# A change to a kernel

A Trainium2 kernel in raw Bass. Each change is traced through the code before it is run; then its result is given, and at the end why.

## The inputs

From the reference program:

~~~python
kernel_name = 'mk_vit_tower_d1_tok_img768_r4_a41bc5'
~~~

The reference program's inputs, by name, type and shape:

~~~text
x: float32 [16, 3, 96, 96]
L0_tok_conv_w: float32 [192, 3, 16, 16]
L0_tok_conv_b: float32 [192]
L0_tok_pos_table: float32 [1024, 192]
L0_attn_w_in: float32 [576, 192]
L0_attn_w_out: float32 [192, 192]
L0_ffn_Wg: float32 [128, 192]
L0_ffn_e_bias: float32 [128]
L0_ffn_W_gate_up: float32 [128, 192, 928]
L0_ffn_W_down: float32 [128, 464, 192]
L0_ffn_Wsg: float32 [192, 928]
L0_ffn_Wsu: float32 [192, 928]
L0_ffn_Wsd: float32 [928, 192]
~~~

## The kernel

This version passes the check below. Parts that the changes do not touch are left out, as marked.

~~~python
from contextlib import ExitStack
import numpy as np
import concourse.bass as bass
from concourse import mybir
F32 = mybir.dt.float32
BF16 = mybir.dt.bfloat16
I32 = mybir.dt.int32
U32 = mybir.dt.uint32
ALU = mybir.AluOpType
ACT = mybir.ActivationFunctionType
AX = mybir.AxisListType
RMAX = bass.bass_isa.ReduceOp.max
IMAGES, CHANNELS, SIDE, PATCH = 16, 3, 96, 16
GRID = SIDE // PATCH
SEQ = GRID * GRID
TOKENS = IMAGES * SEQ
PIXELS = CHANNELS * PATCH * PATCH
PIX_CHUNKS = PIXELS // 128
D = 192
HALF = D // 2
TABLE_SIDE = 32
TT = 96
NT = TOKENS // TT
HEADS, HD = 12, 16
HEADS_HALF = HEADS // 2
PAIRS = IMAGES // 2
SLOT = 64
ROW = HEADS * SEQ
REP = 3
GROUPS = HEADS // REP
E, TOPK, CAP, INNER = 128, 6, 192, 464
WIDE = 2 * INNER
DOWN_FULL = 3
DOWN_REST = INNER - DOWN_FULL * 128
KEPT_MAX = TOKENS * TOPK
XROWS = KEPT_MAX + TT
XCOLS = D + 2
ITEMS_MAX = E + KEPT_MAX // (TT + 1)
PASSES_MAX = ITEMS_MAX // 2 + 1
STEPS, LAG = 2 * NT, 2
RANKS_STEP, TABLES_STEP = 4, 6
MIXED_STEPS = 7
TABLE = ITEMS_MAX + 7
RING = 4
NOWHERE = 65536.0
ROUTE_SCALE = 2.5
MAGIC = 12582912.0
QMAX = 127.0
TINY = 1e-8
EPS = 1e-5
C_IDENT = 0
C_BEFORE = 128
C_ONES = 256
C_POS = 384
C_COUNT = C_POS + TOKENS
C_HEADK = C_COUNT + TABLE
C_HEADV = C_HEADK + HEADS_HALF * SEQ
C_INDEX = C_HEADV + D
C_END = C_INDEX + 3
# ... lines 60 to 78 left out
def table_steps():
    edges = np.arange(1.0 / TABLE_SIDE, 1.0, 1.0 / TABLE_SIDE, dtype=np.float32)
    at = np.arange(0.0, 1.0 - 1e-6, 1.0 / GRID, dtype=np.float32)
    return [int(v) for v in np.searchsorted(edges, at, side="right")]
def vit_tower(nc, patches, conv_w, conv_b, pos_table, w_in, w_out, w_gate, e_bias,
              w_gate_up, w_down, ws_gate, ws_up, ws_down, consts, out):
    steps = table_steps()
    x_rows = nc.dram_tensor("x_rows", [XROWS, XCOLS], F32).ap()
    sums = [nc.dram_tensor(name, [TOKENS + TT, D], F32).ap() for name in ("sums_even", "sums_odd")]
    with ExitStack() as ctx:
        def sem(name):
            return ctx.enter_context(nc.semaphore(name))
        def keep(name, shape, dt=F32):
            return ctx.enter_context(nc.sbuf_tensor(name, shape, dt))
        cst = keep("cst", [128, C_END])
        ident = cst[:, C_IDENT:C_IDENT + 128]
        before = cst[:, C_BEFORE:C_BEFORE + 128]
        ones = cst[:, C_ONES:C_ONES + 128]
        count = cst[:, C_COUNT:C_COUNT + TABLE]
# ... lines 98 to 113 left out
        ps = ctx.enter_context(nc.psum_tensor("ps", [128, 8, 512], F32))
        def bank_b(i, n):
            return ps[:, i, 0:n // 2].bitcast(BF16)
        with ExitStack() as part:
            def attn(name, shape, dt=F32):
                return part.enter_context(nc.sbuf_tensor(name, shape, dt))
# ... lines 120 to 150 left out
        def moe(name, shape, dt=F32):
            return ctx.enter_context(nc.sbuf_tensor(name, shape, dt))
        z2 = moe("z2", [TT, NT, D])
        z2T = moe("z2T", [HALF, 2, TOKENS])
        sig = moe("sig", [TT, NT, E])
        choice = moe("choice", [TT, NT, E])
        top = moe("top", [TT, NT, 8])
        topi = moe("topi", [TT, NT, 8], U32)
        topf = moe("topf", [TT, NT, 8])
        eq = moe("eq", [TT, NT, TOPK, E], BF16)
        mask = moe("mask", [TT, NT, E], BF16)
        place = moe("place", [TT, NT, E])
        late = moe("late", [TT, NT, E])
        pick = moe("pick", [TT, TOPK, E])
        weight = moe("weight", [TT, NT, TOPK])
        dest = moe("dest", [TT, NT, TOPK])
        dest_i = moe("dest_i", [TT, NT, TOPK], I32)
        wsum = moe("wsum", [TT, 3, NT])
        pairs = moe("pairs", [TT, NT, TOPK, XCOLS])
        ecol = moe("ecol", [128, 16])
        ecol_b = moe("ecol_b", [128, 4], BF16)
        kept_b = moe("kept_b", [128, TT], BF16)
# ... lines 173 to 175 left out
        limit = moe("limit", [TT, TABLE + 1])
# ... lines 177 to 188 left out
        sh_g = moe("sh_g", [TT, LAG, INNER])
        sh_u = moe("sh_u", [TT, LAG, INNER])
        sh_i = moe("sh_i", [TT, LAG, INNER])
# ... lines 192 to 195 left out
        def col(i, p=128):
            return sc[0:p, i:i + 1]
# ... lines 198 to 219 left out
        z2_ready, z2T_done, z2T_ready = sem("z2_ready"), sem("z2T_done"), sem("z2T_ready")
        logits_done, sig_ready = sem("logits_done"), sem("sig_ready")
        mask_ready, rank_done, kept_ready, base_done = sem("mask_ready"), sem("rank_done"), sem("kept_ready"), sem("base_done")
        tiles_ready, start_done, hot_ready, table_done = sem("tiles_ready"), sem("start_done"), sem("hot_ready"), sem("table_done")
        tables_ready, pairs_ready, scattered = sem("tables_ready"), sem("pairs_ready"), sem("scattered")
        place_ready, zcopy_ready = sem("place_ready"), sem("zcopy_ready")
        sh_gu_done, sh_silu, sh_u_ready, sh_in_ready = sem("sh_gu_done"), sem("sh_silu"), sem("sh_u_ready"), sem("sh_in_ready")
        sh_T_done, sh_T_ready, sh_y_done, sh_y_ready = sem("sh_T_done"), sem("sh_T_ready"), sem("sh_y_done"), sem("sh_y_ready")
        sums_ready, sums_stored = sem("sums_ready"), sem("sums_stored")
        gu_loaded, d_loaded, rest_loaded, weights_ready = sem("gu_loaded"), sem("d_loaded"), sem("rest_loaded"), sem("weights_ready")
        def both(name):
            return [sem(name + "_even"), sem(name + "_odd")]
# ... lines 232 to 237 left out
        last_loaded, last_added = both("last_loaded"), sem("last_added")
        dve_chain = sem("dve_chain")
        stored = sem("stored")
        block = ctx.enter_context(nc.Block())
        @block.sync
        def _(sp):
            sp.dma_start(cw[:], conv_w).then_inc(ld_conv, 16)
            for i in range(2):
                half = slice(i * TOKENS // 2, (i + 1) * TOKENS // 2)
                sp.dma_start(xp[:, :, half], patches[:, :, half]).then_inc(ld_pix[i], 16)
            sp.dma_start(wi[:], w_in).then_inc(ld_wi, 16)
            sp.dma_start(wo[:], w_out).then_inc(ld_wo, 16)
            for i in range(2):
                part = slice(i * INNER, (i + 1) * INNER)
                sp.dma_start(sh_gu[:, i, :, 0:INNER], ws_gate[:, part].rearrange("(c p) n -> p c n", p=HALF)).then_inc(ld_shared, 16)
                sp.dma_start(sh_gu[:, i, :, INNER:WIDE], ws_up[:, part].rearrange("(c p) n -> p c n", p=HALF)).then_inc(ld_shared, 16)
                full = ws_down[i * INNER:i * INNER + DOWN_FULL * 128, :]
                sp.dma_start(sh_d[:, i, 0:DOWN_FULL, :], full.rearrange("(c p) n -> p c n", p=128)).then_inc(ld_shared, 16)
                sp.dma_start(sh_d[0:DOWN_REST, i, DOWN_FULL, :], ws_down[i * INNER + DOWN_FULL * 128:(i + 1) * INNER, :]).then_inc(ld_shared, 16)
            sp.wait_ge(tables_ready, 1)
            sp.wait_ge(rows_zeroed, 16)
            n_used = sp.value_load(tab[0:1, 4, 1:2], min_val=1, max_val=E)
            with sp.Fori(0, n_used) as i:
                expert = sp.value_load(tab[0:1, 2, bass.ds(i, 1)], min_val=0, max_val=E - 1)
                free_at = sp.value_load(tab[0:1, 3, bass.ds(i, 1)], min_val=1, max_val=ITEMS_MAX + 2)
                sp.wait_ge(yy_done, free_at)
                sp.nop()
                slot = (i + 1) % RING
                sp.dma_start(r_gu[:, bass.ds(slot, 1), :].rearrange("p a (c n) -> p (a c) n", c=2),
                             w_gate_up[bass.ds(expert, 1)].rearrange("a (c p) n -> p (a c) n", p=HALF)).then_inc(gu_loaded, 16)
                sp.dma_start(r_d[:, bass.ds(slot, 1), 0:DOWN_FULL * D].rearrange("p a (c n) -> p (a c) n", n=D),
                             w_down[bass.ds(expert, 1), 0:DOWN_FULL * 128, :].rearrange("a (c p) n -> p (a c) n", p=128)).then_inc(d_loaded, 16)
                sp.dma_start(r_d[0:DOWN_REST, bass.ds(slot, 1), DOWN_FULL * D:(DOWN_FULL + 1) * D].rearrange("p a n -> p (a n)"),
                             w_down[bass.ds(expert, 1), DOWN_FULL * 128:INNER, :].rearrange("a p n -> p (a n)")).then_inc(rest_loaded, 16)
                sp.wait_ge(d_loaded, 16 * i + 16)
                sp.wait_ge(rest_loaded, 16 * i + 16)
                sp.wait_ge(gu_loaded, 16 * i + 16)
                sp.sem_inc(weights_ready, 1)
            passes = sp.value_load(tab[0:1, 4, 2:3], min_val=1, max_val=PASSES_MAX)
            for j in range(2):
                sp.wait_ge(y_added[j], 16 * passes + 16)
                sp.sem_inc(weights_ready, 1)
                sp.dma_start(last[:, j, :, :], sums[j][0:TOKENS, :].rearrange("(t p) d -> p t d", p=TT)).then_inc(last_loaded[j], 16)
            sp.wait_ge(last_added, 1)
            sp.wait_ge(x_loaded[1], 16 * passes + 16)
            sp.sem_inc(weights_ready, 1)
            sp.dma_start(out.rearrange("(t p) d -> p t d", p=TT), last[:, 0, :, :]).then_inc(stored, 16)
            sp.wait_ge(stored, 16)
        @block.gpsimd
        def _(pool):
# ... lines 288 to 293 left out
            def all_max(first, width=1):
                n[0] += 1
                pool.wait_ge(amax, n[0])
                pool.partition_all_reduce(gm[:, first:first + width], am[:, first:first + width], 128, RMAX).then_inc(gmax, 1)
            all_max(0)
            all_max(1)
            all_max(2)
            for kc in range(2):
                pool.wait_ge(zT_ready, 2 * kc + 2)
                pool.tensor_copy(z_rep[:, kc, :, :].rearrange("p b (a k) -> p b a k", a=REP),
                                 zT[:, kc, :].rearrange("p (b k) -> p b k", b=IMAGES).unsqueeze(2).to_broadcast([HALF, IMAGES, REP, SEQ])).then_inc(zrep_ready, 1)
            all_max(3, 3)
            all_max(6)
# ... lines 307 to 311 left out
            pool.dma_start(x_rows.rearrange("(a p) c -> p a c", p=TT),
                           zrow[:, :].unsqueeze(1).to_broadcast([TT, XROWS // TT, XCOLS])).then_inc(rows_zeroed, 16)
            pool.dma_start(sums[0][TOKENS:TOKENS + TT, :], zrow[:, 0:D]).then_inc(y_added[0], 16)
            pool.dma_start(sums[1].rearrange("(a p) d -> p a d", p=TT),
                           zrow[:, 0:D].unsqueeze(1).to_broadcast([TT, NT + 1, D])).then_inc(y_added[1], 16)
            def shared_product(n):
                pool.wait_ge(sh_silu, n + 1)
                pool.wait_ge(sh_u_ready, n + 1)
                if n >= LAG:
                    pool.wait_ge(sh_T_done, n - LAG + 1)
                pool.tensor_tensor(sh_i[:, n % LAG, :], sh_g[:, n % LAG, :], sh_u[:, n % LAG, :], ALU.mult).then_inc(sh_in_ready, 1)
            pool.wait_ge(z2_ready, 1)
            for k in range(TOPK):
                pool.tensor_copy(pairs[:, :, k, 0:D], z2[:, :, :]).then_inc(zcopy_ready, 1)
                shared_product(k)
            for n in range(TOPK, MIXED_STEPS):
                shared_product(n)
            pool.wait_ge(rows_zeroed, 16)
            pool.wait_ge(zcopy_ready, TOPK)
            mixed = MIXED_STEPS
            for i in range(NT):
                pool.wait_ge(pairs_ready, i + 1)
                for k in range(TOPK):
                    pool.indirect_dma_start(x_rows[:, :], bass.IndirectOffsetOnAxis(dest_i[:, i, k:k + 1], 0),
                                            pairs[:, i, k, :], None, bounds_check=XROWS - 1, oob_is_err=False).then_inc(scattered, 16)
                    if k % 3 == 2 and mixed < STEPS:
                        shared_product(mixed)
                        mixed += 1
            pool.wait_ge(tables_ready, 1)
            pool.wait_ge(sums_stored, 16)
            passes = pool.value_load(tab[0:1, 4, 2:3], min_val=1, max_val=PASSES_MAX)
            last_row = pool.to_reg(TOKENS + TT - 1)
            with pool.Fori(0, passes) as i:
                now = pool.snap(i + 1)
                soon = pool.snap(i + 2)
                for j in range(2):
# ... lines 348 to 351 left out
                    pool.indirect_dma_start(sums[q][:, :], bass.IndirectOffsetOnAxis(goal[:, q:q + 1], 0), yrow[:, q, :], None,
                                            bounds_check=last_row, compute_op=ALU.add).then_inc(y_added[q], 16)
        @block.scalar
        def _(act):
            act.dma_start(cst[:], consts).then_inc(ld_const, 16)
            for i in range(GRID):
                for a in range(2):
                    first = steps[i] * TABLE_SIDE + steps[3 * a]
                    step = steps[1] - steps[0]
                    act.dma_start(pos[GRID * i + 3 * a:GRID * i + 3 * a + 3, :],
                                  pos_table[first:first + 2 * step + 1:step, :]).then_inc(ld_pos, 16)
            act.dma_start(pos[SEQ:SEQ + 1, :], conv_b).then_inc(ld_pos, 16)
            act.dma_start(wg[:], w_gate).then_inc(ld_wg, 16)
# ... lines 365 to 411 left out
            for p in range(PAIRS):
                act.wait_ge(cT_done, p + 1)
                act.activation(cT[:, :, 2 * p * SEQ:2 * (p + 1) * SEQ].rearrange("p c (i q) -> p c i q", i=2),
                               bank_b(p % 4, 256)[0:HALF, :].rearrange("p (c i q) -> p c i q", c=2, i=2)[:, :, :, 0:SEQ],
                               ACT.Copy).then_inc(cT_ready, 1)
            act.wait_ge(scaled, 8)
            for i in range(3):
# ... lines 419 to 428 left out
            for g in range(4):
                kc, half = g // 2, g % 2
                act.wait_ge(z2T_done, g + 1)
                act.activation(z2T[:, kc, half * 288:(half + 1) * 288], ps[0:HALF, g, 0:288], ACT.Copy).then_inc(z2T_ready, 1)
            for i in range(2):
                n = 4 if i == 0 else 2
                act.wait_ge(logits_done, i + 1)
                act.activation(sig[:, 4 * i:4 * i + n, :], ps[0:TT, 4 + i, 0:n * E].rearrange("p (a c) -> p a c", a=n), ACT.Sigmoid).then_inc(sig_ready, 1)
            for n in range(STEPS + LAG):
                m = n - LAG
                if n < STEPS:
                    act.wait_ge(sh_gu_done, 2 * n + 1)
                    if m >= 0:
                        act.wait_ge(sh_in_ready, m + 1)
                    act.activation(sh_g[:, n % LAG, :], ps[0:TT, 0, 0:INNER], ACT.Silu).then_inc(sh_silu, 1)
                if m >= 0:
                    act.wait_ge(sh_T_done, m + 1)
                    if m >= 1:
                        act.wait_ge(sh_y_done, m)
                    act.activation(sh_iT[:, 0:DOWN_FULL, :], ps[:, 2, 0:DOWN_FULL * TT].rearrange("p (a c) -> p a c", c=TT), ACT.Copy).then_inc(sh_T_ready, 1)
                    act.activation(sh_iT[0:DOWN_REST, DOWN_FULL, :], ps[0:DOWN_REST, 2, DOWN_FULL * TT:(DOWN_FULL + 1) * TT], ACT.Copy).then_inc(sh_T_ready, 1)
                if n < STEPS:
                    act.wait_ge(sh_gu_done, 2 * n + 2)
                    act.activation(sh_u[:, n % LAG, :], ps[0:TT, 1, 0:INNER], ACT.Copy).then_inc(sh_u_ready, 1)
                if m >= 0 and m % 2:
                    act.wait_ge(sh_y_done, m + 1)
                    act.activation(sh_y[:, m // 2, :], ps[0:TT, 3, 0:D], ACT.Copy).then_inc(sh_y_ready, 1)
            act.wait_ge(sums_ready, 1)
            act.dma_start(sums[0][0:TOKENS, :].rearrange("(t p) d -> p t d", p=TT), sh_y[:, :, :]).then_inc(sums_stored, 16)
            act.wait_ge(tables_ready, 1)
            act.wait_ge(scattered, 16 * NT * TOPK)
            passes = act.value_load(tab[0:1, 4, 2:3], min_val=1, max_val=PASSES_MAX)
            for j in range(2):
                row_j = act.value_load(tab[0:1, 1, j:j + 1], min_val=0, max_val=KEPT_MAX)
                act.dma_start(xt[:, j, :], x_rows[bass.ds(row_j, TT), :]).then_inc((first_x, x_loaded[1])[j], 16)
            act.wait_ge(first_xT, 1)
            act.activation(xT[:, :, :], ps[0:HALF, 4, 0:2 * TT].rearrange("p (a c) -> p a c", a=2), ACT.Copy).then_inc(xT_ready[0], 1)
            act.sem_inc(silu_ready[1], 1)
            with act.Fori(0, passes) as i:
                now = act.snap(i + 1)
                for j in range(2):
                    next_row = act.value_load(tab[0:1, 1, bass.ds(2 * i + (j + 2), 1)], min_val=0, max_val=KEPT_MAX)
                    act.wait_ge(g_done[j], now)
                    act.wait_ge(inner_ready[1 - j], now)
                    act.activation(silu_g[:], ps[0:TT, 0, 0:INNER], ACT.Silu).then_inc(silu_ready[j], 1)
                    act.wait_ge(noted[j], now)
                    act.nop()
                    act.dma_start(xt[:, j, :], x_rows[bass.ds(next_row, TT), :]).then_inc(x_loaded[j], 16)
                    act.wait_ge(xT_done[1 - j], now)
                    act.activation(xT[:, :, :], ps[0:HALF, 4, 0:2 * TT].rearrange("p (a c) -> p a c", a=2), ACT.Copy).then_inc(xT_ready[1 - j], 1)
        @block.tensor
        def _(pe):
# ... lines 481 to 492 left out
            def turned(src, first_bank, ready, done):
                pe.wait_ge(ready, 1)
                for g in range(4):
                    kc, half = g // 2, g % 2
                    for j in range(3):
                        mm = pe.transpose(ps[0:HALF, first_bank + g, j * TT:(j + 1) * TT],
                                          src[:, 3 * half + j, kc * HALF:(kc + 1) * HALF], ident[0:TT, 0:TT])
                    mm.then_inc(done, 1)
# ... lines 501 to 584 left out
            def shared_gate_up(n, up):
                t, half = n // 2, n % 2
                if n >= 1:
                    pe.wait_ge((sh_silu, sh_u_ready)[up], n)
                for kc in range(2):
                    mm = pe.matmul(ps[0:TT, up, 0:INNER], z2T[:, kc, t * TT:(t + 1) * TT],
                                   sh_gu[:, half, kc, up * INNER:(up + 1) * INNER], start=(kc == 0), stop=(kc == 1))
                mm.then_inc(sh_gu_done, 1)
            def shared_turn(n):
                pe.wait_ge(sh_in_ready, n + 1)
                for c in range(DOWN_FULL + 1):
                    rows = 128 if c < DOWN_FULL else DOWN_REST
                    mm = pe.transpose(ps[0:rows, 2, c * TT:(c + 1) * TT], sh_i[:, n % LAG, c * 128:c * 128 + rows], ident[0:TT, 0:TT])
                mm.then_inc(sh_T_done, 1)
            def shared_down(n):
                t, half = n // 2, n % 2
                pe.wait_ge(sh_T_ready, 2 * n + 2)
                if half == 0 and t >= 1:
                    pe.wait_ge(sh_y_ready, t)
                for c in range(DOWN_FULL + 1):
                    rows = 128 if c < DOWN_FULL else DOWN_REST
                    mm = pe.matmul(ps[0:TT, 3, 0:D], sh_iT[0:rows, c, :], sh_d[0:rows, half, c, :],
                                   start=(half == 0 and c == 0), stop=(half == 1 and c == DOWN_FULL))
                mm.then_inc(sh_y_done, 1)
            def ranks():
                for t in range(NT):
                    pe.wait_ge(mask_ready, t + 1)
                    for j in range(t):
                        pe.matmul(ps[0:TT, 6 + t // 4, (t % 4) * E:(t % 4 + 1) * E], ones_b[0:TT, 0:TT], mask[:, j, :], start=(j == 0), stop=False)
                    pe.matmul(ps[0:TT, 6 + t // 4, (t % 4) * E:(t % 4 + 1) * E], before_b[0:TT, 0:TT], mask[:, t, :], start=(t == 0), stop=True)
                pe.wait_ge(sig_ready, 2)
                for t in range(NT):
                    mm = pe.matmul(ps[:, 5, 0:1], mask[:, t, :], ones_b[0:TT, 0:1], start=(t == 0), stop=(t == NT - 1))
                mm.then_inc(rank_done, 1)
            def bases():
                pe.wait_ge(kept_ready, 1)
                pe.matmul(ps[0:TT, 5, 128:256], kept_b[:, :], before_b[:, :], start=True, stop=True)
                pe.matmul(ps[:, 5, 256:260], before_b[:, :], ecol_b[:, :], start=True, stop=True).then_inc(base_done, 1)
            def tables():
                pe.wait_ge(hot_ready, 1)
                for dst, value in ((ps[0:1, 4, 0:TABLE], 0), (ps[0:1, 5, 0:TABLE], 1)):
                    for second in range(2):
                        pe.matmul(dst, ecol[:, 8 + 4 * second + value:9 + 4 * second + value], oh[:, second, :],
                                  start=(second == 0), stop=(second == 1))
                pe.matmul(ps[0:1, 5, 256:256 + TABLE], ecol[:, 10:11], oh[:, 2, :], start=True, stop=True)
                pe.matmul(ps[0:1, 4, 256:256 + TABLE], ecol[:, 11:12], oh[:, 3, :], start=True, stop=True)
                pe.matmul(ps[0:1, 6, 0:2], ones[:, 0:1], ecol[:, 4:6], start=True, stop=True)
                pe.matmul(ps[0:TT, 7, 0:TABLE], lim_col[:, 0, :], oh[:, 0, :], start=True, stop=False)
                pe.matmul(ps[0:TT, 7, 0:TABLE], lim_col[:, 1, :], oh[:, 1, :], start=False, stop=True).then_inc(table_done, 1)
# ... lines 634 to 653 left out
            def turn_x(j, done):
                for kc in range(2):
                    mm = pe.transpose(ps[0:HALF, 4, kc * TT:(kc + 1) * TT], xt[:, j, kc * HALF:(kc + 1) * HALF], ident[0:TT, 0:TT])
                mm.then_inc(done, 1)
# ... lines 658 to 698 left out
        def _(dve):
            chain = [0]
            def link(ins):
                chain[0] += 1
                ins.then_inc(dve_chain, 1)
                dve.wait_ge(dve_chain, chain[0])
            scales = [0]
            def scale(first, unit, size, inverse, n):
                scales[0] += 1
                dve.wait_ge(gmax, n)
                if unit is None:
                    link(dve.tensor_scalar(col(T0), gm[:, first:first + 1], TINY, None, ALU.max))
                else:
                    link(dve.tensor_scalar(col(T0), gm[:, first:first + 1], col(unit), TINY, ALU.mult, ALU.max))
                link(dve.tensor_scalar(col(size), col(T0), 1.0 / QMAX, None, ALU.mult))
                link(dve.reciprocal(col(inverse), col(size)))
                if unit is not None:
                    link(dve.tensor_tensor(col(inverse), col(inverse), col(unit), ALU.mult))
            def root(var, std, t1, t2, n):
                dve.wait_ge(std_ready, n)
                link(dve.reciprocal(t1, std))
                link(dve.tensor_tensor(t2, var, t1, ALU.mult))
                link(dve.tensor_tensor(t1, t2, std, ALU.add))
                link(dve.tensor_scalar(t2, t1, 0.5, None, ALU.mult))
                link(dve.reciprocal(t2, t2))
# ... lines 724 to 741 left out
            def layer_norm(dst, ready, n):
                for t in range(NT):
                    ins = dve.bn_stats(stat[:, t, :], h[:, t, :])
                link(ins)
                for t in range(NT):
                    ins = dve.bn_aggr(mv[:, t, :], stat[:, t, :])
                link(ins)
                dve.tensor_scalar(nrm[:, 0, :], mv[:, :, 1], EPS, None, ALU.add).then_inc(var_ready, 1)
                root(nrm[:, 0, :], nrm[:, 1, :], nrm[:, 2, :], nrm[:, 3, :], n)
                for t in range(NT):
                    ins = dve.tensor_scalar(dst[:, t, :], h[:, t, :], mv[:, t, 0:1], nrm[:, 3, t:t + 1], ALU.subtract, ALU.mult)
                ins.then_inc(ready, 1)
# ... lines 754 to 828 left out
            dve.wait_ge(z_shift, 1)
            dve.tensor_scalar(zq, zq, MAGIC, col(Z_S, TT), ALU.subtract, ALU.mult).then_inc(zq_ready, 1)
            for i in range(3):
                dve.wait_ge(y_done, i + 1)
                ins = dve.tensor_reduce(row[0:TT, 1, i:i + 1], ps[0:TT, 4 + i, 0:2 * D], AX.X, ALU.max, apply_absolute_value=True)
            link(ins)
            dve.tensor_reduce(am[0:TT, 9:10], row[0:TT, 1, 0:3], AX.X, ALU.max).then_inc(amax, 1)
            scale(9, Y_U, Y_S, Y_I, 8)
            dve.sem_inc(scaled, 1)
            dve.wait_ge(y_shift, 3)
            link(dve.tensor_scalar(y_t, y_t, MAGIC, col(Y_S, TT), ALU.subtract, ALU.mult))
            dve.wait_ge(zq_ready, 1)
            dve.tensor_tensor(r, y_t, zq, ALU.add).then_inc(r_ready, 1)
            dve.wait_ge(mean_done, 1)
            link(dve.tensor_scalar(bn[:, 0, :], ps[0:TT, 7, 0:D], 1.0 / TOKENS, None, ALU.mult))
            dve.wait_ge(r_ready, 1)
            dve.tensor_tensor(cen, r, bn[:, 0, :].unsqueeze(1).to_broadcast([TT, NT, D]), ALU.subtract).then_inc(sq_ready, 1)
            dve.wait_ge(sq_done, 1)
            dve.tensor_scalar(bn[:, 0, :], ps[0:TT, 7, D:2 * D], 1.0 / TOKENS, EPS, ALU.mult, ALU.add).then_inc(var_ready, 1)
            root(bn[:, 0, :], bn[:, 1, :], bn2[:, 0, :], bn2[:, 1, :], 2)
            link(dve.tensor_tensor(cen, cen, bn2[:, 1, :].unsqueeze(1).to_broadcast([TT, NT, D]), ALU.mult))
            dve.tensor_reduce(am[0:TT, 10:11], cen, AX.XY, ALU.max, apply_absolute_value=True).then_inc(amax, 1)
            scale(10, None, R_S, R_I, 9)
            dve.sem_inc(scaled, 1)
            dve.wait_ge(rn_shift, 1)
            link(dve.tensor_scalar(y_t, cen, MAGIC, col(R_S, TT), ALU.subtract, ALU.mult))
            link(dve.tensor_tensor(h[:], h[:], y_t, ALU.add))
            layer_norm(z2, z2_ready, 3)
            dve.wait_ge(ld_wg, 32)
            for i in range(2):
                n = 4 if i == 0 else 2
                dve.wait_ge(sig_ready, i + 1)
                link(dve.tensor_tensor(choice[:, 4 * i:4 * i + n, :], sig[:, 4 * i:4 * i + n, :],
                                       bias[:].unsqueeze(1).to_broadcast([TT, n, E]), ALU.add))
                for t in range(4 * i, 4 * i + n):
                    link(dve.max(top[:, t, :], choice[:, t, :]))
                    link(dve.max_index(topi[:, t, :], top[:, t, :], choice[:, t, :]))
                    link(dve.tensor_copy(topf[:, t, :], topi[:, t, :]))
                    link(dve.tensor_tensor(eq[:, t, :, :], count[0:TT, 0:E].unsqueeze(1).to_broadcast([TT, TOPK, E]),
                                           topf[:, t, 0:TOPK].unsqueeze(2).to_broadcast([TT, TOPK, E]), ALU.is_equal))
                    dve.tensor_reduce(late[:, t, :], eq[:, t, :, :].rearrange("p k e -> p e k"), AX.X, ALU.add).then_inc(place_ready, 1)
                    dve.wait_ge(place_ready, t + 1)
                    dve.tensor_copy(mask[:, t, :], late[:, t, :]).then_inc(mask_ready, 1)
            dve.wait_ge(rank_done, 1)
            link(dve.tensor_scalar(ecol[:, 0:1], ps[:, 5, 0:1], float(CAP), None, ALU.min))
            link(dve.tensor_scalar(ecol[:, 1:2], ecol[:, 0:1], 0.0, None, ALU.is_gt))
            link(dve.tensor_scalar(ecol[:, 2:3], ecol[:, 0:1], float(TT), None, ALU.is_gt))
            link(dve.tensor_tensor(ecol[:, 3:4], ecol[:, 1:2], ecol[:, 2:3], ALU.add))
            dve.tensor_copy(ecol_b[:, :], ecol[:, 0:4])
            dve.tensor_copy(kept_b[:, :], ecol[:, 0:1].to_broadcast([128, TT])).then_inc(kept_ready, 1)
            for t in range(NT):
                link(dve.tensor_tensor(pick[:], eq[:, t, :, :], sig[:, t, :].unsqueeze(1).to_broadcast([TT, TOPK, E]), ALU.mult))
                link(dve.tensor_reduce(weight[:, t, :], pick[:], AX.X, ALU.add))
                if t == 0:
                    dve.wait_ge(base_done, 1)
                    dve.tensor_copy(ecol[:, 4:5], ecol[:, 3:4])
                    dve.tensor_copy(ecol[:, 5:6], ecol[:, 1:2])
                    link(dve.tensor_copy(limit[:, 0:E], ps[0:TT, 5, 128:128 + E]))
                    for i in range(2):
                        n = 4 if i == 0 else 2
                        rank = ps[0:TT, 6 + i, 0:n * E].rearrange("p (a e) -> p a e", a=n)
                        link(dve.tensor_scalar(late[:, 4 * i:4 * i + n, :], rank, float(CAP), NOWHERE, ALU.is_ge, ALU.mult))
                        link(dve.tensor_tensor(place[:, 4 * i:4 * i + n, :], rank, late[:, 4 * i:4 * i + n, :], ALU.add))
                    link(dve.tensor_tensor(place[:], place[:], limit[:, 0:E].unsqueeze(1).to_broadcast([TT, NT, E]), ALU.add))
                link(dve.tensor_tensor(pick[:], eq[:, t, :, :], place[:, t, :].unsqueeze(1).to_broadcast([TT, TOPK, E]), ALU.mult))
                link(dve.tensor_reduce(dest[:, t, :], pick[:], AX.X, ALU.add))
                link(dve.tensor_reduce(wsum[:, 0, t:t + 1], weight[:, t, :], AX.X, ALU.add))
                link(dve.tensor_scalar(wsum[:, 1, t:t + 1], wsum[:, 0, t:t + 1], 1e-20, None, ALU.add))
                link(dve.reciprocal(wsum[:, 2, t:t + 1], wsum[:, 1, t:t + 1]))
                dve.tensor_scalar(pairs[:, t, :, D], weight[:, t, :], wsum[:, 2, t:t + 1], ROUTE_SCALE, ALU.mult, ALU.mult)
                dve.tensor_scalar(pairs[:, t, :, D + 1], cst[0:TT, C_INDEX:C_INDEX + 1].to_broadcast([TT, TOPK]), float(t * TT), None, ALU.add)
                dve.tensor_copy(dest_i[:, t, :], dest[:, t, :]).then_inc(pairs_ready, 1)
                if t == 0:
                    dve.tensor_copy(ecol[:, 8:9], ps[:, 5, 257:258])
                    dve.tensor_copy(ecol[:, 12:13], ps[:, 5, 257:258])
                    dve.tensor_copy(ecol[:, 9:10], ps[:, 5, 256:257])
                    dve.tensor_copy(ecol[:, 10:11], cst[:, C_INDEX:C_INDEX + 1])
                    dve.tensor_scalar(ecol[:, 13:14], ps[:, 5, 256:257], float(TT), None, ALU.add)
                    link(dve.tensor_copy(ecol[:, 6:7], ps[:, 5, 259:260]))
                    link(dve.tensor_scalar(ecol[:, 7:8], ecol[:, 6:7], 1.0, None, ALU.add))
                    dve.tensor_tensor(ecol[:, 11:12], ecol[:, 7:8], ecol[:, 3:4], ALU.add)
                    link(dve.tensor_scalar(ecol[:, 14:15], ecol[:, 8:9], float(RING), None, ALU.add))
                    link(dve.tensor_scalar(ecol[:, 15:16], ecol[:, 0:1], float(TT), None, ALU.subtract))
                    for j, (at, on) in enumerate(((6, 1), (7, 2), (8, 1), (14, 1))):
                        dve.tensor_scalar(oh[:, j, :], count, ecol[:, at:at + 1], ecol[:, on:on + 1], ALU.is_equal, ALU.mult)
                    dve.tensor_copy(lim_col[:, 0, :], ecol[:, 0:1].to_broadcast([128, TT]))
                    dve.tensor_copy(lim_col[:, 1, :], ecol[:, 15:16].to_broadcast([128, TT])).then_inc(hot_ready, 1)
            dve.wait_ge(table_done, 1)
            dve.memset(tab[:, 4, :], 0)
            dve.memset(tab[:, 5, 0:1], 1)
            link(dve.tensor_scalar(ecol[0:1, 5:6], ps[0:1, 6, 0:1], 0.5, -0.25, ALU.mult, ALU.add))
# ... lines 920 to 927 left out
            dve.tensor_copy(tab[:, 4, 2:3], ecol[0:1, 5:6])
            dve.tensor_copy(limit[:, 1:TABLE + 1], ps[0:TT, 7, 0:TABLE]).then_inc(tables_ready, 1)
            dve.wait_ge(sh_y_ready, NT)
            dve.tensor_tensor(sh_y[:], sh_y[:], h[:], ALU.add).then_inc(sums_ready, 1)
            dve.wait_ge(sh_T_ready, 2 * STEPS)
            dve.memset(ps[:, 2, 0:(DOWN_FULL + 1) * TT], 0.0).then_inc(bank_zeroed, 1)
            link(dve.memset(cur[:, 1, :], 0.0))
# ... lines 935 to 971 left out
_NAMES = ["patches", "conv_w", "conv_b", "pos_table", "w_in", "w_out", "w_gate", "e_bias",
          "w_gate_up", "w_down", "ws_gate", "ws_up", "ws_down", "consts"]
def kernel(x, L0_tok_conv_w, L0_tok_conv_b, L0_tok_pos_table, L0_attn_w_in, L0_attn_w_out, L0_ffn_Wg,
# ... lines 975 to 977 left out
    def halves(w):
        return np.ascontiguousarray(np.asarray(w).T.reshape(2, HALF, -1).transpose(1, 0, 2))
    x = np.asarray(x).reshape(IMAGES, CHANNELS, GRID, PATCH, GRID, PATCH).transpose(1, 3, 5, 0, 2, 4)
    values = [
        np.ascontiguousarray(x.reshape(128, PIX_CHUNKS, TOKENS)),
        np.ascontiguousarray(np.asarray(L0_tok_conv_w).reshape(D, PIXELS).T.reshape(128, PIX_CHUNKS, D)),
        np.asarray(L0_tok_conv_b).reshape(1, D),
        np.asarray(L0_tok_pos_table),
        halves(L0_attn_w_in), halves(L0_attn_w_out), halves(L0_ffn_Wg),
# ... lines 987 to 991 left out
    for name, a in zip(_NAMES, values):
        arrays[f"in_{name}"] = np.ascontiguousarray(a)
        args.append(nc.dram_tensor(f"in_{name}", a.shape, mybir.dt.from_np(a.dtype), kind="ExternalInput").ap())
    out = nc.dram_tensor("out_h", (IMAGES, SEQ, D), F32, kind="ExternalOutput").ap()
# ... lines 996 to 999 left out
~~~

## The check

Each version is built for the chip and then run in the instruction-level simulator with its race detector on. The run must end, and the outputs must be finite and agree with the reference within bounds. A version can fail by a data race, a semaphore race, a deadlock, NaN or inf, wrong values, a read of memory that it has not written, or a refusal by the build. The simulator fills memory that was never written with NaN and refuses most reads of bytes that still belong to an earlier tile.

## Change 1, to the kernel above

~~~diff
--- before.py
+++ after.py
@@ -39,7 +39,7 @@
 PASSES_MAX = ITEMS_MAX // 2 + 1
 STEPS, LAG = 2 * NT, 2
 RANKS_STEP, TABLES_STEP = 4, 6
-MIXED_STEPS = 7
+POOL_STEPS = 7
 TABLE = ITEMS_MAX + 7
 RING = 4
 NOWHERE = 65536.0
@@ -157,11 +157,13 @@
         top = moe("top", [TT, NT, 8])
         topi = moe("topi", [TT, NT, 8], U32)
         topf = moe("topf", [TT, NT, 8])
+        count_b = moe("count_b", [TT, E], BF16)
+        topb = moe("topb", [TT, NT, TOPK], BF16)
         eq = moe("eq", [TT, NT, TOPK, E], BF16)
         mask = moe("mask", [TT, NT, E], BF16)
         place = moe("place", [TT, NT, E])
         late = moe("late", [TT, NT, E])
-        pick = moe("pick", [TT, TOPK, E])
+        pick = moe("pick", [TT, 2, TOPK, E])
         weight = moe("weight", [TT, NT, TOPK])
         dest = moe("dest", [TT, NT, TOPK])
         dest_i = moe("dest_i", [TT, NT, TOPK], I32)
@@ -320,23 +322,15 @@
                 if n >= LAG:
                     pool.wait_ge(sh_T_done, n - LAG + 1)
                 pool.tensor_tensor(sh_i[:, n % LAG, :], sh_g[:, n % LAG, :], sh_u[:, n % LAG, :], ALU.mult).then_inc(sh_in_ready, 1)
-            pool.wait_ge(z2_ready, 1)
-            for k in range(TOPK):
-                pool.tensor_copy(pairs[:, :, k, 0:D], z2[:, :, :]).then_inc(zcopy_ready, 1)
-                shared_product(k)
-            for n in range(TOPK, MIXED_STEPS):
+            for n in range(POOL_STEPS):
                 shared_product(n)
             pool.wait_ge(rows_zeroed, 16)
             pool.wait_ge(zcopy_ready, TOPK)
-            mixed = MIXED_STEPS
             for i in range(NT):
                 pool.wait_ge(pairs_ready, i + 1)
                 for k in range(TOPK):
                     pool.indirect_dma_start(x_rows[:, :], bass.IndirectOffsetOnAxis(dest_i[:, i, k:k + 1], 0),
                                             pairs[:, i, k, :], None, bounds_check=XROWS - 1, oob_is_err=False).then_inc(scattered, 16)
-                    if k % 3 == 2 and mixed < STEPS:
-                        shared_product(mixed)
-                        mixed += 1
             pool.wait_ge(tables_ready, 1)
             pool.wait_ge(sums_stored, 16)
             passes = pool.value_load(tab[0:1, 4, 2:3], min_val=1, max_val=PASSES_MAX)
@@ -447,9 +441,11 @@
                         act.wait_ge(sh_y_done, m)
                     act.activation(sh_iT[:, 0:DOWN_FULL, :], ps[:, 2, 0:DOWN_FULL * TT].rearrange("p (a c) -> p a c", c=TT), ACT.Copy).then_inc(sh_T_ready, 1)
                     act.activation(sh_iT[0:DOWN_REST, DOWN_FULL, :], ps[0:DOWN_REST, 2, DOWN_FULL * TT:(DOWN_FULL + 1) * TT], ACT.Copy).then_inc(sh_T_ready, 1)
-                if n < STEPS:
+                if n < POOL_STEPS:
                     act.wait_ge(sh_gu_done, 2 * n + 2)
                     act.activation(sh_u[:, n % LAG, :], ps[0:TT, 1, 0:INNER], ACT.Copy).then_inc(sh_u_ready, 1)
+                if n < TOPK:
+                    act.activation(pairs[:, :, n, 0:D], z2[:, :, :], ACT.Copy).then_inc(zcopy_ready, 1)
                 if m >= 0 and m % 2:
                     act.wait_ge(sh_y_done, m + 1)
                     act.activation(sh_y[:, m // 2, :], ps[0:TT, 3, 0:D], ACT.Copy).then_inc(sh_y_ready, 1)
@@ -585,7 +581,10 @@
             def shared_gate_up(n, up):
                 t, half = n // 2, n % 2
                 if n >= 1:
-                    pe.wait_ge((sh_silu, sh_u_ready)[up], n)
+                    if up:
+                        pe.wait_ge(sh_u_ready if n <= POOL_STEPS else sh_in_ready, n)
+                    else:
+                        pe.wait_ge(sh_silu, n)
                 for kc in range(2):
                     mm = pe.matmul(ps[0:TT, up, 0:INNER], z2T[:, kc, t * TT:(t + 1) * TT],
                                    sh_gu[:, half, kc, up * INNER:(up + 1) * INNER], start=(kc == 0), stop=(kc == 1))
@@ -854,51 +853,71 @@
             link(dve.tensor_scalar(y_t, cen, MAGIC, col(R_S, TT), ALU.subtract, ALU.mult))
             link(dve.tensor_tensor(h[:], h[:], y_t, ALU.add))
             layer_norm(z2, z2_ready, 3)
+            def shared_product(n):
+                dve.wait_ge(sh_silu, n + 1)
+                dve.wait_ge(sh_gu_done, 2 * n + 2)
+                dve.wait_ge(sh_T_done, n - LAG + 1)
+                dve.tensor_tensor(sh_i[:, n % LAG, :], sh_g[:, n % LAG, :], ps[0:TT, 1, 0:INNER], ALU.mult).then_inc(sh_in_ready, 1)
             dve.wait_ge(ld_wg, 32)
+            dve.tensor_copy(count_b[:], count[0:TT, 0:E])
             for i in range(2):
-                n = 4 if i == 0 else 2
+                first, n = (0, 4) if i == 0 else (4, 2)
+                tiles = range(first, first + n)
+                some = slice(first, first + n)
                 dve.wait_ge(sig_ready, i + 1)
-                link(dve.tensor_tensor(choice[:, 4 * i:4 * i + n, :], sig[:, 4 * i:4 * i + n, :],
+                link(dve.tensor_tensor(choice[:, some, :], sig[:, some, :],
                                        bias[:].unsqueeze(1).to_broadcast([TT, n, E]), ALU.add))
-                for t in range(4 * i, 4 * i + n):
-                    link(dve.max(top[:, t, :], choice[:, t, :]))
-                    link(dve.max_index(topi[:, t, :], top[:, t, :], choice[:, t, :]))
-                    link(dve.tensor_copy(topf[:, t, :], topi[:, t, :]))
-                    link(dve.tensor_tensor(eq[:, t, :, :], count[0:TT, 0:E].unsqueeze(1).to_broadcast([TT, TOPK, E]),
-                                           topf[:, t, 0:TOPK].unsqueeze(2).to_broadcast([TT, TOPK, E]), ALU.is_equal))
+                for t in tiles:
+                    ins = dve.max(top[:, t, :], choice[:, t, :])
+                link(ins)
+                for t in tiles:
+                    ins = dve.max_index(topi[:, t, :], top[:, t, :], choice[:, t, :])
+                link(ins)
+                link(dve.tensor_copy(topb[:, some, :], topi[:, some, 0:TOPK]))
+                for t in tiles:
+                    link(dve.tensor_tensor(eq[:, t, :, :], count_b[:].unsqueeze(1).to_broadcast([TT, TOPK, E]),
+                                           topb[:, t, :].unsqueeze(2).to_broadcast([TT, TOPK, E]), ALU.is_equal))
                     dve.tensor_reduce(late[:, t, :], eq[:, t, :, :].rearrange("p k e -> p e k"), AX.X, ALU.add).then_inc(place_ready, 1)
-                    dve.wait_ge(place_ready, t + 1)
-                    dve.tensor_copy(mask[:, t, :], late[:, t, :]).then_inc(mask_ready, 1)
-            dve.wait_ge(rank_done, 1)
-            link(dve.tensor_scalar(ecol[:, 0:1], ps[:, 5, 0:1], float(CAP), None, ALU.min))
-            link(dve.tensor_scalar(ecol[:, 1:2], ecol[:, 0:1], 0.0, None, ALU.is_gt))
-            link(dve.tensor_scalar(ecol[:, 2:3], ecol[:, 0:1], float(TT), None, ALU.is_gt))
-            link(dve.tensor_tensor(ecol[:, 3:4], ecol[:, 1:2], ecol[:, 2:3], ALU.add))
-            dve.tensor_copy(ecol_b[:, :], ecol[:, 0:4])
-            dve.tensor_copy(kept_b[:, :], ecol[:, 0:1].to_broadcast([128, TT])).then_inc(kept_ready, 1)
+                dve.wait_ge(place_ready, first + n)
+                dve.tensor_copy(mask[:, some, :], late[:, some, :]).then_inc(mask_ready, n)
+            def chosen(slot, values):
+                return dve.tensor_tensor(pick[:, slot, :, :], eq[:, t, :, :],
+                                         values[:, t, :].unsqueeze(1).to_broadcast([TT, TOPK, E]), ALU.mult)
             for t in range(NT):
-                link(dve.tensor_tensor(pick[:], eq[:, t, :, :], sig[:, t, :].unsqueeze(1).to_broadcast([TT, TOPK, E]), ALU.mult))
-                link(dve.tensor_reduce(weight[:, t, :], pick[:], AX.X, ALU.add))
-                if t == 0:
-                    dve.wait_ge(base_done, 1)
-                    dve.tensor_copy(ecol[:, 4:5], ecol[:, 3:4])
-                    dve.tensor_copy(ecol[:, 5:6], ecol[:, 1:2])
-                    link(dve.tensor_copy(limit[:, 0:E], ps[0:TT, 5, 128:128 + E]))
-                    for i in range(2):
-                        n = 4 if i == 0 else 2
-                        rank = ps[0:TT, 6 + i, 0:n * E].rearrange("p (a e) -> p a e", a=n)
-                        link(dve.tensor_scalar(late[:, 4 * i:4 * i + n, :], rank, float(CAP), NOWHERE, ALU.is_ge, ALU.mult))
-                        link(dve.tensor_tensor(place[:, 4 * i:4 * i + n, :], rank, late[:, 4 * i:4 * i + n, :], ALU.add))
-                    link(dve.tensor_tensor(place[:], place[:], limit[:, 0:E].unsqueeze(1).to_broadcast([TT, NT, E]), ALU.add))
-                link(dve.tensor_tensor(pick[:], eq[:, t, :, :], place[:, t, :].unsqueeze(1).to_broadcast([TT, TOPK, E]), ALU.mult))
-                link(dve.tensor_reduce(dest[:, t, :], pick[:], AX.X, ALU.add))
+                link(chosen(0, sig))
+                link(dve.tensor_reduce(weight[:, t, :], pick[:, 0, :, :], AX.X, ALU.add))
                 link(dve.tensor_reduce(wsum[:, 0, t:t + 1], weight[:, t, :], AX.X, ALU.add))
                 link(dve.tensor_scalar(wsum[:, 1, t:t + 1], wsum[:, 0, t:t + 1], 1e-20, None, ALU.add))
                 link(dve.reciprocal(wsum[:, 2, t:t + 1], wsum[:, 1, t:t + 1]))
                 dve.tensor_scalar(pairs[:, t, :, D], weight[:, t, :], wsum[:, 2, t:t + 1], ROUTE_SCALE, ALU.mult, ALU.mult)
                 dve.tensor_scalar(pairs[:, t, :, D + 1], cst[0:TT, C_INDEX:C_INDEX + 1].to_broadcast([TT, TOPK]), float(t * TT), None, ALU.add)
+                if t == 0:
+                    dve.wait_ge(rank_done, 1)
+                    link(dve.tensor_scalar(ecol[:, 0:1], ps[:, 5, 0:1], float(CAP), None, ALU.min))
+                    dve.tensor_scalar(ecol[:, 1:2], ecol[:, 0:1], 0.0, None, ALU.is_gt)
+                    link(dve.tensor_scalar(ecol[:, 2:3], ecol[:, 0:1], float(TT), None, ALU.is_gt))
+                    link(dve.tensor_tensor(ecol[:, 3:4], ecol[:, 1:2], ecol[:, 2:3], ALU.add))
+                    dve.tensor_copy(ecol_b[:, :], ecol[:, 0:4])
+                    dve.tensor_copy(kept_b[:, :], ecol[:, 0:1].to_broadcast([128, TT])).then_inc(kept_ready, 1)
+                    for i in range(2):
+                        n = 4 if i == 0 else 2
+                        rank = ps[0:TT, 6 + i, 0:n * E].rearrange("p (a e) -> p a e", a=n)
+                        ins = dve.tensor_scalar(late[:, 4 * i:4 * i + n, :], rank, float(CAP), NOWHERE, ALU.is_ge, ALU.mult)
+                    link(ins)
+                    for i in range(2):
+                        n = 4 if i == 0 else 2
+                        rank = ps[0:TT, 6 + i, 0:n * E].rearrange("p (a e) -> p a e", a=n)
+                        ins = dve.tensor_tensor(place[:, 4 * i:4 * i + n, :], rank, late[:, 4 * i:4 * i + n, :], ALU.add)
+                    link(ins)
+                    dve.wait_ge(base_done, 1)
+                    link(dve.tensor_copy(limit[:, 0:E], ps[0:TT, 5, 128:128 + E]))
+                link(dve.tensor_tensor(place[:, t, :], place[:, t, :], limit[:, 0:E], ALU.add))
+                link(chosen(1, place))
+                link(dve.tensor_reduce(dest[:, t, :], pick[:, 1, :, :], AX.X, ALU.add))
                 dve.tensor_copy(dest_i[:, t, :], dest[:, t, :]).then_inc(pairs_ready, 1)
                 if t == 0:
+                    dve.tensor_copy(ecol[:, 4:5], ecol[:, 3:4])
+                    dve.tensor_copy(ecol[:, 5:6], ecol[:, 1:2])
                     dve.tensor_copy(ecol[:, 8:9], ps[:, 5, 257:258])
                     dve.tensor_copy(ecol[:, 12:13], ps[:, 5, 257:258])
                     dve.tensor_copy(ecol[:, 9:10], ps[:, 5, 256:257])
@@ -907,12 +926,14 @@
                     link(dve.tensor_copy(ecol[:, 6:7], ps[:, 5, 259:260]))
                     link(dve.tensor_scalar(ecol[:, 7:8], ecol[:, 6:7], 1.0, None, ALU.add))
                     dve.tensor_tensor(ecol[:, 11:12], ecol[:, 7:8], ecol[:, 3:4], ALU.add)
-                    link(dve.tensor_scalar(ecol[:, 14:15], ecol[:, 8:9], float(RING), None, ALU.add))
+                    dve.tensor_scalar(ecol[:, 14:15], ecol[:, 8:9], float(RING), None, ALU.add)
                     link(dve.tensor_scalar(ecol[:, 15:16], ecol[:, 0:1], float(TT), None, ALU.subtract))
                     for j, (at, on) in enumerate(((6, 1), (7, 2), (8, 1), (14, 1))):
                         dve.tensor_scalar(oh[:, j, :], count, ecol[:, at:at + 1], ecol[:, on:on + 1], ALU.is_equal, ALU.mult)
                     dve.tensor_copy(lim_col[:, 0, :], ecol[:, 0:1].to_broadcast([128, TT]))
                     dve.tensor_copy(lim_col[:, 1, :], ecol[:, 15:16].to_broadcast([128, TT])).then_inc(hot_ready, 1)
+                elif t <= STEPS - POOL_STEPS:
+                    shared_product(POOL_STEPS + t - 1)
             dve.wait_ge(table_done, 1)
             dve.memset(tab[:, 4, :], 0)
             dve.memset(tab[:, 5, 0:1], 1)
~~~

### Trace

1. The hunks, in the diff's order.
 - `MIXED_STEPS` becomes `POOL_STEPS`, still 7.
 - New SBUF: `count_b` [96,128] BF16 and `topb` [96,6,6] BF16. `pick` doubles to [96,2,6,128] F32.
 - Pool loses the `z2_ready` wait, the six copies into `pairs`, and the products mixed among the scatters. It keeps products 0..6.
 - ACT writes `sh_u` only for n<7 and gains six copies `z2` -> `pairs` on `zcopy_ready`.
 - PE `shared_gate_up(n, 1)` waits on `sh_u_ready` for n<=7, else on `sh_in_ready`.
 - DVE gains products that read PSUM bank 1 and increment `sh_in_ready`. It batches top-k, adds `mask_ready` by 4 and by 2, and reorders the `ecol`, `late`, `place` and `limit` work.
 - The `ecol[:, 14:15]` link goes, and `elif t <= STEPS - POOL_STEPS` calls the products.

2. Counts. NT = 576/96 = 6, STEPS = 12, LAG = 2. Pool runs n = 0..6. DVE runs n = 7+t-1 for t = 1..5, so 7..11. All twelve products exist once, and `sh_in_ready` ends at 12. No missing increment here.

3. Is `z2` finished when ACT copies it? The ACT queue earlier waits `z2T_done`, which PE increments after `pe.wait_ge(ready, 1)` in `turned`. The source argument of that call is unseen, but the ACT copies also follow `sh_gu_done`, whose matmuls read `z2T`. That chain begins at `z2_ready`. ACT writes columns 0:D, while DVE writes columns D and D+1, which are disjoint. The scatter still has `pool.wait_ge(zcopy_ready, TOPK)`, and ACT provides six increments. ACT SBUF-to-SBUF copies are legal.

4. Bf16 top-k. `count_b` holds 0..127 and `topb` indices 0..127, all exact in bf16, so `is_equal` is unchanged. `count_b` is written without a link, but the linked `choice` add follows it on the FIFO Vector queue, and its completion is waited for before `eq`. The `max` loop links its last instruction, then `max_index` does the same. `topb` is linked. The reduction sums at most six ones.

5. `mask_ready`: after batch 0, `place_ready` reaches 4 and the mask copy adds 4; batch 1 reaches 6 and adds 2. PE waits 1..4 are met by the first copy, which wrote tiles 0..3, and 5..6 by the second. The Trainium skill's overview says compute semaphores increment by 1; whether the builder refuses 4 on a compute instruction is not shown. A small residual risk stays.

6. Ranks and bases. `rank_done` now covers the early reads of banks 6 and 7, since matmuls complete in program order. `bases` writes bank 5 only, and it needs `kept_ready`, which follows the read of `ps[:, 5, 0:1]`. `limit` is copied after `base_done`, then read for t = 0..5 before the final `limit[:, 1:...]` write on the same engine. Each `place[:, t, :]` receives the limit once. `ecol[:, 1:2]` is covered by the linked write of 2:3, and column 14 by the linked write of 15. Columns 4 and 5 are filled before `hot_ready`. The two `pick` slots are each linked before reduction.

7. Could this deadlock? `tables` needs `hot_ready`, issued at t = 0 before any DVE product. Gate-up 7 needs `sh_u_ready >= 7`, supplied by ACT n = 6. Gate-up 8 needs `sh_in_ready >= 8`, supplied after DVE product 7, which needs `sh_gu_done >= 16`, from gate-up 7. The last product, 11, needs `sh_gu_done >= 24` and `sh_T_done >= 10`; turn 9 needs product 9. No cycle appears in the printed lines. The PE step loop is left out.

8. Bank 1. DVE reads `ps[0:TT, 1, 0:INNER]`, its only PSUM input, with `sh_g` in SBUF, which is legal. PE overwrites for n = 8 after count 8, which requires all of products 0..7. ACT's last bank 1 read, n = 6, precedes gate-up 7. No bank conflict there.

9. Now the handover on `sh_in_ready`: is Pool's product 6 ordered before DVE's product 7? Pool product 6 waits `sh_silu` 7, `sh_u_ready` 7 and `sh_T_done` 5. DVE product 7 waits:
 - `sh_silu` 8: ACT silu(7) had m = 5 and waited `sh_in_ready >= 6`, so products 0..5.
 - `sh_gu_done` 16: gate-up(7,1) waited `sh_u_ready >= 7`, the ACT copy and not the Pool product.
 - `sh_T_done` 6: turn(5) waited `sh_in_ready >= 6`.
 None of these demands 7. `tables` and `hot_ready` do not involve Pool, and DVE waits on nothing from Pool's scatter.

10. Follow one allowed schedule. The count stands at 6 with Pool still multiplying product 6 into `sh_i` slot 0. DVE completes product 7 into slot 1 and increments to 7. PE `shared_turn(6)` has `pe.wait_ge(sh_in_ready, 7)`, which opens and reads slot 0 while Pool writes it. ACT at n = 8 has the same wait, m+1 = 7, and overwrites `sh_g` slot 0, which Pool still reads. Formerly one engine made every increment, so value 7 meant product 6. Now either engine's increment can meet it.

11. Could the unseen PE loop close this? It would have to issue turn(6) before gate-up(7,1). ACT at n = 7 takes turn 5, and only at n = 8 takes turn 6. That matches turn(n-LAG) in step n, so turn(6) falls after gate-up 7. An earlier placement would close the gap but does not fit the lag. In actual timing Pool probably finishes well before DVE reaches t = 1, so the values may come out right; the ordering is still missing.

12. Later handovers: products 8..11 are all DVE, in order. Slot reuse of `sh_i` is held by `sh_T_done`, and `sh_g` reuse by ACT's `sh_in_ready` wait. Only the 6/7 boundary is open.

13. Space grows by 3072 + 256 + 72 = 3400 bytes per partition. The total cannot be formed from the printed lines.

14. Weighing: routing arithmetic, `pairs` and bank 1 hold. The leading fault is two unordered increments of `sh_in_ready` from Pool and DVE, where a wait for 7 can be met by either. The data race on `sh_i` and `sh_g` is its consequence. The forecast is a semaphore race, with doubt from the unseen PE loop.

Verdict before the run: it fails with a semaphore race (chance of passing: 30 in 100).

### Result

The version failed with a semaphore race.

~~~text
SemaphoreRace: DVE (I-2127) increments semaphore 180:sh_in_ready from 7 to 8 and is not ordered after PE (I-1314)'s wait for it >= 7, which can be met by Pool (I-242) (incremented it to 7) and also by this update: on hardware the wait may pass after either.
~~~

## Trying a fix

Steps 9 and 10 found this: I-2127 is DVE product 7 (7 to 8), I-242 Pool product 6, I-1314 turn(6)'s wait for 7. The repair tried here orders product 7 after Pool's seventh increment; one DVE wait also covers ACT's wait for 7 at n = 8.

~~~diff
--- before.py
+++ after.py
@@ -858,4 +858,5 @@
                 dve.wait_ge(sh_gu_done, 2 * n + 2)
                 dve.wait_ge(sh_T_done, n - LAG + 1)
+                dve.wait_ge(sh_in_ready, n)
                 dve.tensor_tensor(sh_i[:, n % LAG, :], sh_g[:, n % LAG, :], ps[0:TT, 1, 0:INNER], ALU.mult).then_inc(sh_in_ready, 1)
             dve.wait_ge(ld_wg, 32)
~~~

Before DVE product 7 the count can reach 7 only through Pool, so every later increment follows those that a wait for 7 counts. For n = 8..11 the wait is on DVE's own earlier products. Pool product 6 needs nothing from DVE product 7, so no cycle appears, and no space is added. The remaining risk is a second fault, in the reordered routing work or the left-out PE loop, that this message hid. Chance of passing: 84 in 100.

The patched version passed the check.

The run confirms that one DVE wait for `n` clears the race and exposes no second fault; the patched version was not run on a chip. It cures the fault: the seventh increment can now come only from Pool. The plan's wait is not the only repair: ordering product 7's increment after both waits for 7, in PE's turn(6) and in ACT at n = 8, would also meet the rule. It gives up the overlap of Pool product 6 with DVE product 7. For products 8..11 the wait adds no order, since gate-up `n` already waits for `sh_in_ready >= n`. No other printed place needs mending.

## Why change 1 failed

The deciding rule, settled from the check's tools: for a `wait_ge` on a semaphore whose increments are all equal, as those of `sh_in_ready` are, an increment that the wait did not count is safe only when it is ordered after that wait, or after the increments that the wait counted. Before the change Pool made every increment of `sh_in_ready`, so its queue supplied that order. The data on a chip could be wrong, since the engines run independently, as the Trainium skill's architecture overview says. No run on a chip is shown for the failing version.

The trace in hindsight. The forecast was right. Step 9 decided it and holds: the waits of product 7 recount to 8, 16 and 6, and none requires Pool's seventh increment. Step 10 took DVE's increment first, while the run had Pool's first; the missing order allows both.

Step 11 inferred the placement of turn(6) in the left-out PE lines; the message settles that no order there closed the gap. The deadlock check in step 7 and the link from `z2T` to `z2_ready` in step 3 also rested partly on unseen lines. Step 5's doubt about adding 4 to `mask_ready` is settled for this check only, since the patched version keeps `then_inc(mask_ready, n)` and passes.

To carry over. When part of a product sequence moves to a second engine but keeps incrementing one counting semaphore, check at the handover whether the new engine's first increment is ordered after the old engine's last, or after the waits for that last value.
